# A change to a kernel

A Trainium2 kernel in raw Bass. Each change is traced through the code before it is run; then its result is given, and at the end why.

## The inputs

From the reference program:

~~~python
kernel_name = 'mk_prb_d1_jaxref_r4_dbcecd'
_drawn_inputs = setup_inputs
def setup_inputs(seed: int=0):
    np.random.seed(seed)
    _w = jnp.asarray
    def _L0_attn_setup():
        import jax, jax.numpy as jnp
        import numpy as np
        B, L, D_IN, D_OUT, H, WIN = (1, 512, 256, 256, 16, 64)
        D_H = D_OUT // H
        key = jax.random.key(seed)
        ks = jax.random.split(key, 5)
        s = 0.02
        return {'x': jax.random.normal(ks[0], (B, L, D_IN), dtype=jnp.float32), 'Wq': jax.random.normal(ks[1], (D_IN, D_OUT), dtype=jnp.float32) * s, 'Wk': jax.random.normal(ks[2], (D_IN, D_OUT), dtype=jnp.float32) * s, 'Wv': jax.random.normal(ks[3], (D_IN, D_OUT), dtype=jnp.float32) * s, 'Wo': jax.random.normal(ks[4], (D_OUT, D_IN), dtype=jnp.float32) * s}
    _L0_attn_in = _L0_attn_setup()
    def _L0_ffn_setup():
        import jax, jax.numpy as jnp
        import numpy as np
        EPS = 1e-06
        LN_EPS = 1e-05
        def _absmean_core(W):
            gamma = jnp.mean(jnp.abs(W)) + EPS
            Ws = W / gamma
            Wq = jnp.sign(Ws) * jnp.minimum(jnp.round(jnp.abs(Ws)), 1.0)
            return (Wq, gamma)
        @jax.custom_vjp
        def absmean(W):
            return _absmean_core(W)[0]
        def _absmean_fwd(W):
            Wq, gamma = _absmean_core(W)
            return (Wq, gamma)
        def _absmean_bwd(gamma, g):
            return (g / gamma,)
        absmean.defvjp(_absmean_fwd, _absmean_bwd)
        def layernorm(x, w, b, eps=LN_EPS):
            mu = jnp.mean(x, axis=-1, keepdims=True)
            var = jnp.mean((x - mu) ** 2, axis=-1, keepdims=True)
            return (x - mu) * jax.lax.rsqrt(var + eps) * w + b
        key = jax.random.key(seed)
        k1, k2, k3 = jax.random.split(key, 3)
        d, h = (256, 1024)
        B, T = (8, 512)
        return {'x': jax.random.normal(k1, (B, T, d), jnp.float32), 'W_fc': jax.random.normal(k2, (h, d), jnp.float32), 'ln_w': jnp.ones((h,), jnp.float32), 'ln_b': jnp.zeros((h,), jnp.float32), 'W_proj': jax.random.normal(k3, (d, h), jnp.float32)}
    _L0_ffn_in = _L0_ffn_setup()
    _d = {'L0_attn_x': _L0_attn_in['x'], 'L0_attn_Wq': _L0_attn_in['Wq'], 'L0_attn_Wk': _L0_attn_in['Wk'], 'L0_attn_Wv': _L0_attn_in['Wv'], 'L0_attn_Wo': _L0_attn_in['Wo'], 'L0_ffn_W_fc': _L0_ffn_in['W_fc'], 'L0_ffn_ln_w': _L0_ffn_in['ln_w'], 'L0_ffn_ln_b': _L0_ffn_in['ln_b'], 'L0_ffn_W_proj': _L0_ffn_in['W_proj']}
    _x0 = _d['L0_attn_x']
    _d['L0_attn_x'] = jax.random.normal(jax.random.fold_in(jax.random.key(seed), 1), (8, 512, 256), dtype=_x0.dtype)
    del _x0
    return _d
def setup_inputs(seed=0):
    import zlib
    import numpy as np
    out = dict(_drawn_inputs(seed))
    spreads = {'L0_ffn_ln_w': (1.0, 0.2), 'L0_ffn_ln_b': (0.0, 0.1)}
    factors = {'L0_attn_Wq': 8.0, 'L0_attn_Wk': 8.0, 'L0_attn_Wv': 8.0, 'L0_attn_Wo': 8.0}
    for name, (base, spread) in spreads.items():
        noise = np.random.default_rng([zlib.crc32(name.encode()), seed]).standard_normal(out[name].shape)
        drawn = base * np.exp(spread * noise) if base else spread * noise
        out[name] = jnp.asarray(drawn.astype(out[name].dtype))
    for name, factor in factors.items():
        out[name] = (out[name] * factor).astype(out[name].dtype)
    return out
~~~

## The kernel

This version passes the check below. Parts that the changes do not touch are left out, as marked.

~~~python
import concourse.bass as bass
from concourse import mybir
from contextlib import ExitStack
def attention_and_ternary_ffn(
    nc: bass.Bass,
    x: bass.AP,
    w_q: bass.AP,
    w_k: bass.AP,
    w_v: bass.AP,
    w_o: bass.AP,
    w_fc: bass.AP,
    ln_w: bass.AP,
    ln_b: bass.AP,
    w_proj: bass.AP,
    out: bass.AP,
):
    fp32 = mybir.dt.float32
    fp16 = mybir.dt.float16
    bf16 = mybir.dt.bfloat16
    u32 = mybir.dt.uint32
    ALU = mybir.AluOpType
    ACT = mybir.ActivationFunctionType
    AX = mybir.AxisListType
    P = 128
    NB, L, D = x.shape
    HID = w_fc.shape[1]
    H = 16
    DH = D // H
    W = 64
    NT = L // P
    KD = D // P
    NH = HID // P
    NF = NH // 2
    NJ = L // W
    NP = H // 2
    HALF = NJ // 2
    VC = 2 * DH + 1
    LN_EPS = 1e-5
    EPS = 1e-6
    NEG = -1e38
    SMALLEST = 2.0 ** -100
    ctx = ExitStack()
    with ctx:
        def sb(name, shape, dt):
            return ctx.enter_context(nc.sbuf_tensor(name, shape, dt))
        def sem(name):
            return ctx.enter_context(nc.semaphore(name))
# ... lines 48 to 54 left out
        lnw_s = sb("lnw_s", [P, NH], fp32)
# ... lines 56 to 85 left out
        gel = sb("gel", [P, NF, 2, L], fp32)
# ... lines 87 to 90 left out
        g_hi = sb("g_hi", [P, NH, L], fp16)
        g_lo = sb("g_lo", [P, NH, L], fp16)
        negmax = sb("negmax", [P, NJ, NP], fp32)
        mt = sb("mt", [4 * NP, 2, 3, P], bf16)
        mt_left = sb("mt_left", [4 * NP, 2, 2, P], fp32)
        shift = sb("shift", [P, NJ, NP * P], bf16)
        PB = 3
# ... lines 98 to 108 left out
        moments = sb("moments", [P, NT, 2], fp32)
        msq = sb("msq", [P, NT], fp32)
        var2 = sb("var2", [P, NT], fp32)
# ... lines 112 to 117 left out
        scratch = nc.dram_tensor("qk_scratch", [2, 2, D, L], fp16, kind="Internal").ap()
        big = [ctx.enter_context(nc.psum_tensor(f"big{i}", [P, 2, 512], fp32)) for i in range(3)]
        small = [ctx.enter_context(nc.psum_tensor(f"small{i}", [P, 512], fp32)) for i in range(2)]
        PER = {}
        def event(name, per, unit=1, ahead=0):
            PER[name] = (sem(name), per * unit, unit, per * unit if ahead else 0)
            return name
# ... lines 125 to 137 left out
        proj_done = event("proj_done", NT)
        st_done = event("st_done", NJ)
        pv_done = event("pv_done", NJ)
        ct_done = event("ct_done", 2)
        wo_done = event("wo_done", NT)
        xt_hi_ready = event("xt_hi_ready", 1)
        qk_hi_ready = event("qk_hi_ready", 2)
        v_hi_ready = event("v_hi_ready", 1)
        gelu_ready = event("gelu_ready", NF)
        square_ready = event("square_ready", NF)
        exp_ready = event("exp_ready", NJ)
        p_hi_ready = event("p_hi_ready", NJ, ahead=1)
        ct_hi_ready = event("ct_hi_ready", 2)
        xn_ready = event("xn_ready", 1)
# ... lines 152 to 154 left out
        v_ready = event("v_ready", 1)
        g_hi_ready = event("g_hi_ready", NH)
        g_ready = event("g_ready", NH)
        max_ready = event("max_ready", NJ, ahead=1)
        mt_ready = event("mt_ready", 2, ahead=1)
        halves_ready = event("halves_ready", 1)
        moments_ready = event("moments_ready", 1, ahead=1)
        var_ready = event("var_ready", 1)
        proj_added = event("proj_added", NT, ahead=1)
        ffn_ready = event("ffn_ready", NT)
        rden_ready = event("rden_ready", NJ)
        ctx_ready = event("ctx_ready", NJ, ahead=1)
        ct_ready = event("ct_ready", 2, ahead=1)
        y_ready = event("y_ready", NT, ahead=1)
        ln_step = event("ln_step", 2)
        back_step = event("back_step", 9)
        res_ready = event("res_ready", 1)
        rstd_ready = event("rstd_ready", 1)
        rstd2_ready = event("rstd2_ready", 1)
        SUMS = 2 * (NF - 1)
        sum_ready = event("sum_ready", SUMS)
        ON_POOL = (2, 5)
        p_lo_pool = event("p_lo_pool", len(ON_POOL))
        p_lo_dve = event("p_lo_dve", NJ - len(ON_POOL))
        w_loaded = sem("w_loaded")
        fc_loaded = sem("fc_loaded")
        ln_loaded = sem("ln_loaded")
        pool_const = sem("pool_const")
        consts_ready = sem("consts_ready")
        dve_pre = sem("dve_pre")
        red_ready = sem("red_ready")
# ... lines 186 to 188 left out
        csum_done = sem("csum_done")
        weights_ready = sem("weights_ready")
        proj_t_ready = sem("proj_t_ready")
        csum_ready = sem("csum_ready")
        def count(b, name, n):
            _, per, unit, start = PER[name]
            return b * per + (n * unit + start)
        def wait(eng, b, name, n):
            eng.wait_ge(PER[name][0], count(b, name, n))
        def sig(name):
            return PER[name][0], PER[name][2]
        def start_ahead(eng, *names):
            for name in names:
                eng.sem_inc(PER[name][0], PER[name][3])
        FRONT = [("xt", 0), ("qk", 0), ("qk", 1), ("v", 0), ("fc", 0), ("fc", 1), ("fc", 2), ("fc", 3)]
        BOTH = [("sa", 0), ("sa", 1), ("sa", 2), ("mom", 0), ("sa", 3), ("xt", 0), ("sa", 4), ("mt", 0),
                ("proj", 0), ("sa", 5), ("sa", 6), ("proj", 1), ("sa", 7), ("qk", 0), ("mt", 1), ("st", 0),
                ("st", 1), ("proj", 2), ("st", 2), ("pv", 0), ("st", 3), ("pv", 1), ("qk", 1), ("st", 4),
                ("pv", 2), ("st", 5), ("pv", 3), ("proj", 3), ("st", 6), ("pv", 4), ("ct", 0), ("st", 7),
                ("pv", 5), ("pv", 6), ("pv", 7), ("v", 0), ("fc", 0), ("fc", 1), ("ct", 1), ("fc", 2),
                ("wo", 0), ("wo", 1), ("fc", 3), ("wo", 2), ("wo", 3)]
        BACK = [j for j in BOTH if j not in FRONT]
        READ_OUT = {"xt": xt_ready, "qk": qk_ready, "v": v_ready, "fc": gelu_ready, "sa": max_ready,
                    "mt": mt_ready, "mom": moments_ready, "proj": proj_added, "st": p_hi_ready,
                    "pv": ctx_ready, "ct": ct_ready, "wo": y_ready}
        IN_BIG = ("xt", "qk", "v", "fc", "sa", "st")
        slot = {}
        for ring, is_big in ((big, True), (small, False)):
            for i, j in enumerate([j for j in BOTH if (j[0] in IN_BIG) == is_big]):
                slot[j] = ring[i % len(ring)]
        def wait_slot(eng, b, order, i):
# ... lines 220 to 224 left out
            elif order is not FRONT:
                backs = [j for j in BOTH if slot[j] is mine and j not in FRONT]
                fronts = [j for j in BOTH if slot[j] is mine and j in FRONT]
                kind, n = backs[-1]
                assert PER[READ_OUT[kind]][3]
# ... lines 230 to 235 left out
        def _(sp):
            def load_x(b):
                sp.dma_start(x_in[:], x[b].rearrange("(t p) d -> p t d", p=P)).then_inc(*sig(x_loaded))
            def write_scratch(b, s):
                for part, ready in enumerate((qk_hi_ready, qk_ready)):
                    wait(sp, b, ready, s + 1)
                    sp.dma_start(scratch[s, part].rearrange("(k p) n -> p k n", p=P),
                                 qk_split[:, s, :, part]).then_inc(*sig(scratch_written[s]))
# ... lines 244 to 257 left out
            def shift_values(b):
                for part, ready in enumerate((v_hi_ready, v_ready)):
                    wait(sp, b, ready, 1)
                    sp.dma_start(v_odd[0:W, part, 1:NT], v_even[W:P, part, 0:NT - 1]).then_inc(*sig(v_shifted))
                    sp.dma_start(v_odd[W:P, part], v_even[0:W, part]).then_inc(*sig(v_shifted))
            def load_shift(b, h):
                wait(sp, b, mt_ready, h + 1)
                for c in range(3):
                    sp.dma_start(shift[W + c:W + c + 1, h * HALF:(h + 1) * HALF, :], mt[:, h, c, :]).then_inc(
                        *sig(shift_loaded[h]))
            def store(b):
                for t in range(NT):
                    wait(sp, b, y_ready, t + 1)
                    sp.dma_start(out[b, t * P:(t + 1) * P, :], y_out[:, t]).then_inc(*sig(stored))
# ... lines 272 to 287 left out
            with sp.Fori(0, NB - 1) as b:
# ... lines 289 to 302 left out
                load_x(nxt)
                wait(sp, b, st_done, NJ)
                load_stacks(b + 1)
                shift_values(b + 1)
# ... lines 307 to 313 left out
        def _(pool):
            g = nc.gpsimd
            steps = [0]
            def step(ins):
                steps[0] += 1
                ins.then_inc(pool_const, 1)
                pool.wait_ge(pool_const, steps[0])
            def token_rstd(b):
                wait(pool, b, veps_ready, 1)
                g.tensor_tensor(rstd[:], veps[:], expo[:], ALU.pow).then_inc(*sig(rstd_ready))
            def hidden_rstd(b):
                wait(pool, b, var_ready, 1)
                g.tensor_tensor(rstd2[:], var2[:], expo[:], ALU.pow).then_inc(*sig(rstd2_ready))
            def residual(b):
                wait(pool, b, x_loaded, 1)
                wait(pool, b, proj_added, 0)
                g.tensor_tensor(res[:], x_in[:], csum[:, 1:2, :].broadcast_to([P, NT, D]), ALU.add).then_inc(
                    *sig(res_ready))
            def hidden_sums(b):
                for i in range(1, NF):
                    for kind, src, ready in ((0, gel, gelu_ready), (1, gsq, square_ready)):
                        wait(pool, b, ready, i + 1)
                        if i > 1:
                            wait(pool, b, sum_ready, 2 * (i - 1) + kind - 1)
                        first = src[:, 0] if i == 1 else gsum[:, kind]
                        g.tensor_tensor(gsum[:, kind], first, src[:, i], ALU.add).then_inc(*sig(sum_ready))
            def lower_part(b, j):
                wait(pool, b, p_hi_ready, j + 1)
                g.tensor_tensor(p_lo[:, j % PB], probs[:, j % PB], p_hi[:, j % PB], ALU.subtract).then_inc(
                    *sig(p_lo_pool))
            step(g.memset(ident[:], 0.0))
# ... lines 345 to 370 left out
            step(g.affine_select(out=sh, in_=sh, compare_op=ALU.not_equal, fill=1.0, base=0,
                                 pattern=[[0, NJ * H], [1, W]], channel_multiplier=-1))
            step(g.memset(q_stack[:].bitcast(u32), 0))
            step(g.memset(k_stack[:, :, 0:W].bitcast(u32), 0))
            step(g.memset(v_odd[0:W, :, 0], 0.0))
            step(g.memset(v_even[:, 0, :, :, 2 * DH:], 1.0))
            g.memset(v_even[:, 1, :, :, 2 * DH:], 0.0).then_inc(consts_ready, 1)
            pool.wait_ge(csum_ready, 1)
            residual(0)
            hidden_sums(0)
            with pool.Fori(0, NB - 1) as b:
                for v in [count(b, name, n) for name, n in (
                        (var_ready, 1), (p_hi_ready, ON_POOL[0] + 1), (p_hi_ready, ON_POOL[1] + 1))] + [
                        count(b + 1, name, n) for name, n in (
                            (veps_ready, 1), (x_loaded, 1), (proj_added, 0), (gelu_ready, 2), (gelu_ready, 3),
                            (gelu_ready, 4), (sum_ready, 1), (sum_ready, 2), (sum_ready, 3), (sum_ready, 4))]:
                    pool.compute_val(v)
                token_rstd(b + 1)
                hidden_rstd(b)
                for j in ON_POOL:
                    lower_part(b, j)
                residual(b + 1)
                hidden_sums(b + 1)
            last = NB - 1
            hidden_rstd(last)
            for j in ON_POOL:
                lower_part(last, j)
        @block.scalar
        def _(act):
            s = nc.scalar
            def xt_upper(b):
                wait(act, b, xt_done, 1)
                s.activation(xt_hi[:], slot["xt", 0][:], ACT.Copy).then_inc(*sig(xt_hi_ready))
            def qk_upper(b, i):
                wait(act, b, qk_done, i + 1)
                s.activation(qk_split[:, i, :, 0, :], slot["qk", i][:], ACT.Copy).then_inc(*sig(qk_hi_ready))
            def v_upper(b):
                wait(act, b, v_done, 1)
                s.activation(v_even[:, 0, :, :, 0:2 * DH],
                             slot["v", 0][:].rearrange("p k (t i d) -> p (k t) i d", i=NP, d=2 * DH),
                             ACT.Copy).then_inc(*sig(v_hi_ready))
            def gelu(b, i):
                wait(act, b, fc_done, i + 1)
                s.activation(gel[:, i], slot["fc", i][:], ACT.Gelu).then_inc(*sig(gelu_ready))
            def square(b, i):
                wait(act, b, gelu_ready, i + 1)
                s.activation(gsq[:, i], gel[:, i], ACT.Square).then_inc(*sig(square_ready))
            def exp(b, j):
                wait(act, b, st_done, j + 1)
                if j >= PB:
                    wait(act, b, pv_done, j - PB + 1)
                st = slot["st", j][:].rearrange("p a (u n) -> p (a u) n", n=P)
                s.activation(probs[:, j % PB], st, ACT.Exp, scale=exp_scale[:, 0:1]).then_inc(*sig(exp_ready))
                s.activation(p_hi[:, j % PB], st, ACT.Exp, scale=exp_scale[:, 0:1]).then_inc(*sig(p_hi_ready))
            def context_upper(b, h):
                wait(act, b, ct_done, h + 1)
                s.activation(ct_hi[:].rearrange("p u (j q) -> p j u q", q=W)[:, h * HALF:(h + 1) * HALF],
                             slot["ct", h][:].rearrange("p (j u q) -> p j u q", u=2, q=W),
                             ACT.Copy).then_inc(*sig(ct_hi_ready))
            def both(b, front, back):
                f = b + 1
                if front:
                    xt_upper(f)
                    qk_upper(f, 0)
                for j in range(4):
                    exp(b, j)
                if front:
                    qk_upper(f, 1)
                for j in range(4, 7):
                    exp(b, j)
                context_upper(b, 0)
                exp(b, 7)
                if front:
                    v_upper(f)
                    gelu(f, 0)
                    gelu(f, 1)
                context_upper(b, 1)
                if front:
                    square(f, 0)
                    square(f, 1)
                    gelu(f, 2)
                    square(f, 2)
                    gelu(f, 3)
                    square(f, 3)
            start_ahead(act, p_hi_ready)
            xt_upper(0)
            qk_upper(0, 0)
            qk_upper(0, 1)
            v_upper(0)
            for i in range(NF):
                gelu(0, i)
                square(0, i)
            with act.Fori(0, NB - 1) as b:
                both(b, True, True)
            both(NB - 1, False, True)
        @block.vector
        def _(dve):
            v = nc.vector
            pre = [0]
            def link_pre(ins):
                pre[0] += 1
                ins.then_inc(dve_pre, 1)
                dve.wait_ge(dve_pre, pre[0])
            def link(ins, b, name, n):
                ins.then_inc(*sig(name))
                wait(dve, b, name, n)
            def statistics(b):
                wait(dve, b, x_loaded, 1)
                for t in range(NT):
                    last = v.bn_stats(bn6[:, t], x_in[:, t])
                link(last, b, ln_step, 1)
                v.memset(veps[:], 0.0)
                for t in range(NT):
                    last = v.bn_aggr(mv[:, t], bn6[:, t])
                link(last, b, ln_step, 2)
                v.tensor_scalar(veps[:], mv[:, :, 1], LN_EPS, None, ALU.add).then_inc(*sig(veps_ready))
            def normalize(b):
                wait(dve, b, rstd_ready, 1)
                for t in range(NT):
                    last = v.tensor_scalar(xn[:, t], x_in[:, t], mv[:, t, 0:1], rstd[:, t:t + 1],
                                           ALU.subtract, ALU.mult)
                last.then_inc(*sig(xn_ready))
            def xt_lower(b):
                wait(dve, b, xt_hi_ready, 1)
                v.tensor_tensor(xt_lo[:], slot["xt", 0][:], xt_hi[:], ALU.subtract).then_inc(*sig(xt_ready))
            def qk_lower(b, i):
                wait(dve, b, qk_hi_ready, i + 1)
                v.tensor_tensor(qk_split[:, i, :, 1, :], slot["qk", i][:], qk_split[:, i, :, 0, :],
                                ALU.subtract).then_inc(*sig(qk_ready))
            def v_lower(b):
                wait(dve, b, v_hi_ready, 1)
                v.tensor_tensor(v_even[:, 1, :, :, 0:2 * DH],
                                slot["v", 0][:].rearrange("p k (t i d) -> p (k t) i d", i=NP, d=2 * DH),
                                v_even[:, 0, :, :, 0:2 * DH], ALU.subtract).then_inc(*sig(v_ready))
            def split_gelu(b, i):
                wait(dve, b, gelu_ready, i + 1)
                for a in range(2):
                    v.tensor_scalar(g_hi[:, 2 * i + a], gel[:, i, a], lnw_s[:, 2 * i + a:2 * i + a + 1], None,
                                    ALU.mult).then_inc(*sig(g_hi_ready))
                for a in range(2):
                    wait(dve, b, g_hi_ready, 2 * i + a + 1)
                    v.scalar_tensor_tensor(out=g_lo[:, 2 * i + a], in0=gel[:, i, a],
                                           scalar=lnw_s[:, 2 * i + a:2 * i + a + 1], in1=g_hi[:, 2 * i + a],
                                           op0=ALU.mult, op1=ALU.subtract).then_inc(*sig(g_ready))
            def maximum(b, j):
                wait(dve, b, sa_done, j + 1)
                v.tensor_reduce(negmax[:, j], slot["sa", j][:].rearrange("p a (u k) -> p (a u) k", k=P),
                                AX.X, ALU.max, negate=True).then_inc(*sig(max_ready))
            def split_maxima(b, h):
                wait(dve, b, mt_done, h + 1)
                row = slot["mt", h][0:4 * NP, 0:P]
                link(v.tensor_copy(mt[:, h, 0], row), b, back_step, 3 * (1 + h) + 1)
                link(v.tensor_tensor(mt_left[:, h, 0], row, mt[:, h, 0], ALU.subtract), b, back_step, 3 * (1 + h) + 2)
                link(v.tensor_copy(mt[:, h, 1], mt_left[:, h, 0]), b, back_step, 3 * (1 + h) + 3)
                v.tensor_tensor(mt[:, h, 2], mt_left[:, h, 0], mt[:, h, 1], ALU.subtract).then_inc(*sig(mt_ready))
            def add_halves(b):
                wait(dve, b, sum_ready, SUMS)
                v.tensor_tensor(gsum2[:], gsum[:, :, 0], gsum[:, :, 1], ALU.add).then_inc(*sig(halves_ready))
            def hidden_moments(b):
                wait(dve, b, mom_done, 1)
                v.tensor_scalar(moments[:], slot["mom", 0][:, 0:2 * NT].rearrange("p (t a) -> p t a", a=2),
                                1.0 / HID, None, ALU.mult).then_inc(*sig(moments_ready))
                wait(dve, b, moments_ready, 1)
                link(v.tensor_tensor(msq[:], moments[:, :, 0], moments[:, :, 0], ALU.mult), b, back_step, 1)
                link(v.tensor_tensor(var2[:], moments[:, :, 1], msq[:], ALU.subtract), b, back_step, 2)
                v.tensor_scalar(var2[:], var2[:], 0.0, LN_EPS, ALU.max, ALU.add).then_inc(*sig(var_ready))
            def hidden_scales(b):
                wait(dve, b, rstd2_ready, 1)
                v.tensor_scalar(rs2[:], rstd2[:], pow2[:, 4:5], None, ALU.mult)
                link(v.scalar_tensor_tensor(out=nrm2[:], in0=moments[:, :, 0], scalar=-1.0, in1=rstd2[:],
                                            op0=ALU.mult, op1=ALU.mult), b, back_step, 3)
            def add_projection(b, t):
                wait(dve, b, proj_done, t + 1)
                if t == 0:
                    wait(dve, b, res_ready, 1)
                v.scalar_tensor_tensor(out=y_tmp[:, t], in0=slot["proj", t][:, 0:D], scalar=rs2[:, t:t + 1],
                                       in1=res[:, t], op0=ALU.mult, op1=ALU.add).then_inc(*sig(proj_added))
                wait(dve, b, proj_added, t + 1)
                v.scalar_tensor_tensor(out=y_ffn[:, t], in0=csum[:, 0], scalar=nrm2[:, t:t + 1],
                                       in1=y_tmp[:, t], op0=ALU.mult, op1=ALU.add).then_inc(*sig(ffn_ready))
            def lower_part(b, j):
                if j not in ON_POOL:
                    wait(dve, b, p_hi_ready, j + 1)
                    v.tensor_tensor(p_lo[:, j % PB], probs[:, j % PB], p_hi[:, j % PB], ALU.subtract).then_inc(
                        *sig(p_lo_dve))
            def scale_context(b, j):
                wait(dve, b, pv_done, j + 1)
                pv = slot["pv", j][:, 0:NP * VC].rearrange("p (u c) -> p u c", c=VC)
                v.reciprocal(rden[:, j], pv[:, :, 2 * DH]).then_inc(*sig(rden_ready))
                wait(dve, b, rden_ready, j + 1)
                for a in range(2):
                    part = slice(a * W, (a + 1) * W)
                    last = v.tensor_tensor(ctxn[part, j], pv[part, :, a * DH:(a + 1) * DH],
                                           rden[part, j].unsqueeze(2).broadcast_to([W, NP, DH]), ALU.mult)
                last.then_inc(*sig(ctx_ready))
            def context_lower(b, h):
                wait(dve, b, ct_hi_ready, h + 1)
                v.tensor_tensor(ct_lo[:].rearrange("p u (j q) -> p j u q", q=W)[:, h * HALF:(h + 1) * HALF],
                                slot["ct", h][:].rearrange("p (j u q) -> p j u q", u=2, q=W),
                                ct_hi[:].rearrange("p u (j q) -> p j u q", q=W)[:, h * HALF:(h + 1) * HALF],
                                ALU.subtract).then_inc(*sig(ct_ready))
            def add_attention(b, t):
                wait(dve, b, wo_done, t + 1)
                if t == 0:
                    wait(dve, b, stored, 0)
                    wait(dve, b, ffn_ready, NT)
                v.scalar_tensor_tensor(out=y_out[:, t], in0=slot["wo", t][:, 0:D], scalar=attn_scale[:, 0:1],
                                       in1=y_ffn[:, t], op0=ALU.mult, op1=ALU.add).then_inc(*sig(y_ready))
            def both(b, front):
                f = b + 1
                if front:
                    statistics(f)
                maximum(b, 0)
                maximum(b, 1)
                add_halves(b)
                maximum(b, 2)
                if front:
                    wait(dve, b, xt_done, 1)
                    normalize(f)
                hidden_moments(b)
                maximum(b, 3)
                if front:
                    xt_lower(f)
                maximum(b, 4)
                hidden_scales(b)
                split_maxima(b, 0)
                add_projection(b, 0)
                maximum(b, 5)
                maximum(b, 6)
                add_projection(b, 1)
                maximum(b, 7)
                if front:
                    qk_lower(f, 0)
                split_maxima(b, 1)
                lower_part(b, 0)
                add_projection(b, 2)
                lower_part(b, 1)
                scale_context(b, 0)
                lower_part(b, 2)
                scale_context(b, 1)
                lower_part(b, 3)
                if front:
                    qk_lower(f, 1)
                scale_context(b, 2)
                lower_part(b, 4)
                scale_context(b, 3)
                add_projection(b, 3)
                lower_part(b, 5)
                scale_context(b, 4)
                lower_part(b, 6)
                context_lower(b, 0)
                scale_context(b, 5)
                lower_part(b, 7)
                scale_context(b, 6)
                scale_context(b, 7)
                if front:
                    v_lower(f)
                    split_gelu(f, 0)
                context_lower(b, 1)
                if front:
                    split_gelu(f, 1)
                add_attention(b, 0)
                add_attention(b, 1)
                if front:
                    split_gelu(f, 2)
                add_attention(b, 2)
                add_attention(b, 3)
                if front:
                    split_gelu(f, 3)
            start_ahead(dve, max_ready, mt_ready, moments_ready, proj_added, ctx_ready, ct_ready, y_ready)
            statistics(0)
            dve.wait_ge(w_loaded, 64)
            v.tensor_reduce(red[:, 0:4], w_raw.rearrange("p a k n -> p a (k n)"), AX.X, ALU.max,
                            apply_absolute_value=True)
            dve.wait_ge(ln_loaded, 32)
            v.tensor_reduce(red[:, 4:5], lnw[:], AX.X, ALU.max, apply_absolute_value=True).then_inc(red_ready, 1)
            normalize(0)
            dve.wait_ge(fc_loaded, 32)
            v.tensor_reduce(red[:, 5:6], fc_raw.rearrange("p k n -> p (k n)"), AX.X, ALU.add,
                            apply_absolute_value=True)
            v.tensor_reduce(red[:, 6:7], proj_raw.rearrange("p k n -> p (k n)"), AX.X, ALU.add,
                            apply_absolute_value=True).then_inc(red_ready, 1)
            dve.wait_ge(red_done, 1)
            link_pre(v.tensor_scalar(scaled[:, 0:5], redall[:, 0:5], SMALLEST, None, ALU.max))
            link_pre(v.tensor_scalar(pow2[:].bitcast(u32), scaled[:, 0:5].bitcast(u32), 0x7F800000, None,
                                     ALU.bitwise_and))
            link_pre(v.reciprocal(inv2[:], pow2[:]))
            v.tensor_scalar(exp_scale[:], pow2[:, 0:1], pow2[:, 1:2], DH ** -0.5, ALU.mult, ALU.mult)
            v.tensor_scalar(attn_scale[:], pow2[:, 2:3], pow2[:, 3:4], None, ALU.mult)
            v.tensor_scalar(lnw_s[:], lnw[:], inv2[:, 4:5], None, ALU.mult)
            for i in range(4):
                last = v.tensor_scalar(w_hi[:, i], w_raw[:, i], inv2[:, i:i + 1], None, ALU.mult)
            link_pre(last)
            for i in range(4):
                last = v.scalar_tensor_tensor(out=w_lo[:, i], in0=w_raw[:, i], scalar=inv2[:, i:i + 1],
                                              in1=w_hi[:, i], op0=ALU.mult, op1=ALU.subtract)
            last.then_inc(weights_ready, 1)
            xt_lower(0)
            dve.wait_ge(red_done, 2)
            link_pre(v.tensor_scalar(scaled[:, 5:7], redall[:, 5:7], 1.0 / (D * HID), EPS, ALU.mult, ALU.add))
            v.tensor_scalar(theta[:], scaled[:, 5:7], 0.5, None, ALU.mult)
            link_pre(v.tensor_scalar(ntheta[:], scaled[:, 5:7], -0.5, None, ALU.mult))
            bl = below.rearrange("p (k n) -> p k n", k=KD)
            link_pre(v.tensor_scalar(bl, fc_raw, ntheta[:, 0:1], None, ALU.is_lt))
            v.scalar_tensor_tensor(out=fc_t[:], in0=fc_raw, scalar=theta[:, 0:1], in1=bl,
                                   op0=ALU.is_gt, op1=ALU.subtract).then_inc(weights_ready, 1)
            qk_lower(0, 0)
            qk_lower(0, 1)
            dve.wait_ge(weights_ready, 2)
            bl = below.rearrange("p (k n) -> p k n", k=NH)
            link_pre(v.tensor_scalar(bl, proj_raw, ntheta[:, 1:2], None, ALU.is_lt))
            v.scalar_tensor_tensor(out=proj_t32, in0=proj_raw, scalar=theta[:, 1:2], in1=bl,
                                   op0=ALU.is_gt, op1=ALU.subtract).then_inc(proj_t_ready, 1)
            dve.wait_ge(proj_t_ready, 1)
            v.tensor_copy(proj_t[:], proj_t32).then_inc(weights_ready, 1)
            v_lower(0)
            dve.wait_ge(crow_done, 1)
            v.tensor_copy(crow[:], small[0][0:1, :]).then_inc(crow_ready, 1)
            dve.wait_ge(csum_done, 1)
            v.tensor_copy(csum[:].rearrange("p a n -> p (a n)"), small[1][:]).then_inc(csum_ready, 1)
            for i in range(NF):
                split_gelu(0, i)
            with dve.Fori(0, NB - 1) as b:
                both(b, True)
            both(NB - 1, False)
        @block.tensor
        def _(pe):
            mm = nc.tensor.matmul
            PARTS = ((0, 0), (0, 1), (1, 0))
            xt = (xt_hi, xt_lo)
            wt = (w_hi, w_lo)
            gt = (g_hi, g_lo)
            cts = (ct_hi, ct_lo)
            ps_hl = (p_hi, p_lo)
            def job(b, kind, n):
                ps = slot[kind, n]
                if kind == "xt":
                    wait(pe, b, xn_ready, 1)
                    for k in range(KD):
# ... lines 710 to 712 left out
                    last.then_inc(*sig(xt_done))
                elif kind == "qk":
                    if n == 0:
                        wait(pe, b, xt_ready, 1)
                    for m in range(KD):
                        i = 0
                        for k in range(KD):
                            for pw, px in PARTS:
                                last = mm(ps[:, m], wt[pw][:, n, k, m * P:(m + 1) * P], xt[px][:, k],
                                          start=(i == 0), stop=(i == 3 * KD - 1))
                                i += 1
                    last.then_inc(*sig(qk_done))
                elif kind == "v":
                    for t in range(NT):
                        i = 0
                        for k in range(KD):
                            for px, pw in PARTS:
                                last = mm(ps[:, t // 2, (t % 2) * D:(t % 2 + 1) * D],
                                          xt[px][:, k, t * P:(t + 1) * P], wt[pw][:, 2, k],
                                          start=(i == 0), stop=(i == 3 * KD - 1))
                                i += 1
# ... lines 734 to 786 left out
                elif kind == "pv":
                    if n in ON_POOL:
                        wait(pe, b, p_lo_pool, ON_POOL.index(n) + 1)
                    else:
                        wait(pe, b, p_lo_dve, n + 1 - sum(j < n for j in ON_POOL))
                    if n == 0:
                        wait(pe, b, v_shifted, 4)
# ... lines 794 to 814 left out
            def run(b, order):
                for i, (kind, n) in enumerate(order):
                    wait_slot(pe, b, order, i)
                    job(b + 1 if (kind, n) in FRONT and order is not FRONT else b, kind, n)
            pe.wait_ge(pool_const, 3)
            for i, (kind, n) in enumerate(FRONT):
                if kind == "qk" and n == 0:
                    pe.wait_ge(weights_ready, 1)
                if kind == "fc" and n == 0:
                    pe.wait_ge(weights_ready, 2)
                wait_slot(pe, 0, FRONT, i)
                job(0, kind, n)
# ... lines 827 to 833 left out
            pe.wait_ge(crow_ready, 1)
            mm(small[1][:], ones[0:1, :], crow[:], start=True, stop=True).then_inc(csum_done, 1)
            pe.wait_ge(csum_ready, 1)
            pe.wait_ge(weights_ready, 3)
            with pe.Fori(0, NB - 1) as b:
                run(b, BOTH)
            run(NB - 1, BACK)
_OUT_SHAPE = (8, 512, 256)
def kernel(**inputs):
# ... lines 843 to 847 left out
    def by_pair(w):
        return w.reshape(256, 8, 2, 16).transpose(0, 2, 3, 1).reshape(256, 256)
# ... lines 850 to 862 left out
    for name, a in laid.items():
        a = _np.ascontiguousarray(a)
        arrays[f"in_{name}"] = a
        args.append(nc.dram_tensor(f"in_{name}", a.shape, mybir.dt.from_np(a.dtype), kind="ExternalInput").ap())
    args.append(nc.dram_tensor("out_0", _OUT_SHAPE, mybir.dt.float32, kind="ExternalOutput").ap())
# ... lines 868 to 871 left out
~~~

## The check

Each version is built for the chip and then run in the instruction-level simulator with its race detector on. The run must end, and the outputs must be finite and agree with the reference within bounds. A version can fail by a data race, a semaphore race, a deadlock, NaN or inf, wrong values, a read of memory that it has not written, or a refusal by the build. The simulator fills memory that was never written with NaN and refuses most reads of bytes that still belong to an earlier tile.

## Change 1, to the kernel above

~~~diff
--- before.py
+++ after.py
@@ -173,7 +173,7 @@
         rstd2_ready = event("rstd2_ready", 1)
         SUMS = 2 * (NF - 1)
         sum_ready = event("sum_ready", SUMS)
-        ON_POOL = (2, 5)
+        ON_POOL = (1, 3, 5)
         p_lo_pool = event("p_lo_pool", len(ON_POOL))
         p_lo_dve = event("p_lo_dve", NJ - len(ON_POOL))
         w_loaded = sem("w_loaded")
@@ -201,12 +201,12 @@
             for name in names:
                 eng.sem_inc(PER[name][0], PER[name][3])
         FRONT = [("xt", 0), ("qk", 0), ("qk", 1), ("v", 0), ("fc", 0), ("fc", 1), ("fc", 2), ("fc", 3)]
-        BOTH = [("sa", 0), ("sa", 1), ("sa", 2), ("mom", 0), ("sa", 3), ("xt", 0), ("sa", 4), ("mt", 0),
-                ("proj", 0), ("sa", 5), ("sa", 6), ("proj", 1), ("sa", 7), ("qk", 0), ("mt", 1), ("st", 0),
-                ("st", 1), ("proj", 2), ("st", 2), ("pv", 0), ("st", 3), ("pv", 1), ("qk", 1), ("st", 4),
-                ("pv", 2), ("st", 5), ("pv", 3), ("proj", 3), ("st", 6), ("pv", 4), ("ct", 0), ("st", 7),
-                ("pv", 5), ("pv", 6), ("pv", 7), ("v", 0), ("fc", 0), ("fc", 1), ("ct", 1), ("fc", 2),
-                ("wo", 0), ("wo", 1), ("fc", 3), ("wo", 2), ("wo", 3)]
+        BOTH = [("sa", 0), ("sa", 1), ("sa", 2), ("sa", 3), ("xt", 0), ("sa", 4), ("mt", 0), ("qk", 0),
+                ("sa", 5), ("sa", 6), ("qk", 1), ("sa", 7), ("mom", 0), ("proj", 0), ("mt", 1), ("st", 0),
+                ("proj", 1), ("st", 1), ("st", 2), ("pv", 0), ("proj", 2), ("st", 3), ("pv", 1), ("st", 4),
+                ("pv", 2), ("proj", 3), ("st", 5), ("pv", 3), ("st", 6), ("pv", 4), ("st", 7), ("fc", 0),
+                ("pv", 5), ("fc", 1), ("pv", 6), ("ct", 0), ("pv", 7), ("v", 0), ("wo", 0), ("fc", 2),
+                ("wo", 1), ("ct", 1), ("fc", 3), ("wo", 2), ("wo", 3)]
         BACK = [j for j in BOTH if j not in FRONT]
         READ_OUT = {"xt": xt_ready, "qk": qk_ready, "v": v_ready, "fc": gelu_ready, "sa": max_ready,
                     "mt": mt_ready, "mom": moments_ready, "proj": proj_added, "st": p_hi_ready,
@@ -380,7 +380,7 @@
             hidden_sums(0)
             with pool.Fori(0, NB - 1) as b:
                 for v in [count(b, name, n) for name, n in (
-                        (var_ready, 1), (p_hi_ready, ON_POOL[0] + 1), (p_hi_ready, ON_POOL[1] + 1))] + [
+                        (var_ready, 1), *((p_hi_ready, j + 1) for j in ON_POOL))] + [
                         count(b + 1, name, n) for name, n in (
                             (veps_ready, 1), (x_loaded, 1), (proj_added, 0), (gelu_ready, 2), (gelu_ready, 3),
                             (gelu_ready, 4), (sum_ready, 1), (sum_ready, 2), (sum_ready, 3), (sum_ready, 4))]:
@@ -427,31 +427,37 @@
                 s.activation(ct_hi[:].rearrange("p u (j q) -> p j u q", q=W)[:, h * HALF:(h + 1) * HALF],
                              slot["ct", h][:].rearrange("p (j u q) -> p j u q", u=2, q=W),
                              ACT.Copy).then_inc(*sig(ct_hi_ready))
-            def both(b, front, back):
+            def gelu_upper(b, i):
+                wait(act, b, gelu_ready, i + 1)
+                for a in range(2):
+                    s.activation(g_hi[:, 2 * i + a], gel[:, i, a], ACT.Copy,
+                                 scale=lnw_s[:, 2 * i + a:2 * i + a + 1]).then_inc(*sig(g_hi_ready))
+            def both(b, front):
                 f = b + 1
+                gelu_upper(b, 2)
+                gelu_upper(b, 3)
                 if front:
                     xt_upper(f)
                     qk_upper(f, 0)
-                for j in range(4):
+                    qk_upper(f, 1)
+                for j in range(NJ):
                     exp(b, j)
                 if front:
-                    qk_upper(f, 1)
-                for j in range(4, 7):
-                    exp(b, j)
+                    gelu(f, 0)
                 context_upper(b, 0)
-                exp(b, 7)
-                if front:
+                if front:
+                    gelu(f, 1)
                     v_upper(f)
-                    gelu(f, 0)
-                    gelu(f, 1)
-                context_upper(b, 1)
-                if front:
                     square(f, 0)
                     square(f, 1)
                     gelu(f, 2)
+                context_upper(b, 1)
+                if front:
+                    gelu_upper(f, 0)
+                    gelu(f, 3)
                     square(f, 2)
-                    gelu(f, 3)
                     square(f, 3)
+                    gelu_upper(f, 1)
             start_ahead(act, p_hi_ready)
             xt_upper(0)
             qk_upper(0, 0)
@@ -460,9 +466,12 @@
             for i in range(NF):
                 gelu(0, i)
                 square(0, i)
+            act.wait_ge(weights_ready, 1)
+            gelu_upper(0, 0)
+            gelu_upper(0, 1)
             with act.Fori(0, NB - 1) as b:
-                both(b, True, True)
-            both(NB - 1, False, True)
+                both(b, True)
+            both(NB - 1, False)
         @block.vector
         def _(dve):
             v = nc.vector
@@ -502,13 +511,9 @@
                 v.tensor_tensor(v_even[:, 1, :, :, 0:2 * DH],
                                 slot["v", 0][:].rearrange("p k (t i d) -> p (k t) i d", i=NP, d=2 * DH),
                                 v_even[:, 0, :, :, 0:2 * DH], ALU.subtract).then_inc(*sig(v_ready))
-            def split_gelu(b, i):
-                wait(dve, b, gelu_ready, i + 1)
+            def gelu_lower(b, i):
+                wait(dve, b, g_hi_ready, 2 * i + 2)
                 for a in range(2):
-                    v.tensor_scalar(g_hi[:, 2 * i + a], gel[:, i, a], lnw_s[:, 2 * i + a:2 * i + a + 1], None,
-                                    ALU.mult).then_inc(*sig(g_hi_ready))
-                for a in range(2):
-                    wait(dve, b, g_hi_ready, 2 * i + a + 1)
                     v.scalar_tensor_tensor(out=g_lo[:, 2 * i + a], in0=gel[:, i, a],
                                            scalar=lnw_s[:, 2 * i + a:2 * i + a + 1], in1=g_hi[:, 2 * i + a],
                                            op0=ALU.mult, op1=ALU.subtract).then_inc(*sig(g_ready))
@@ -578,65 +583,61 @@
                                        in1=y_ffn[:, t], op0=ALU.mult, op1=ALU.add).then_inc(*sig(y_ready))
             def both(b, front):
                 f = b + 1
-                if front:
-                    statistics(f)
                 maximum(b, 0)
                 maximum(b, 1)
-                add_halves(b)
+                if front:
+                    statistics(f)
                 maximum(b, 2)
+                maximum(b, 3)
                 if front:
                     wait(dve, b, xt_done, 1)
                     normalize(f)
+                maximum(b, 4)
+                split_maxima(b, 0)
+                if front:
+                    xt_lower(f)
+                gelu_lower(b, 2)
+                maximum(b, 5)
+                if front:
+                    qk_lower(f, 0)
+                maximum(b, 6)
+                gelu_lower(b, 3)
+                if front:
+                    qk_lower(f, 1)
+                add_halves(b)
+                maximum(b, 7)
                 hidden_moments(b)
-                maximum(b, 3)
-                if front:
-                    xt_lower(f)
-                maximum(b, 4)
+                split_maxima(b, 1)
                 hidden_scales(b)
-                split_maxima(b, 0)
                 add_projection(b, 0)
-                maximum(b, 5)
-                maximum(b, 6)
+                lower_part(b, 0)
                 add_projection(b, 1)
-                maximum(b, 7)
-                if front:
-                    qk_lower(f, 0)
-                split_maxima(b, 1)
-                lower_part(b, 0)
+                lower_part(b, 2)
+                scale_context(b, 0)
                 add_projection(b, 2)
-                lower_part(b, 1)
-                scale_context(b, 0)
-                lower_part(b, 2)
                 scale_context(b, 1)
-                lower_part(b, 3)
-                if front:
-                    qk_lower(f, 1)
+                lower_part(b, 4)
                 scale_context(b, 2)
-                lower_part(b, 4)
+                add_projection(b, 3)
                 scale_context(b, 3)
-                add_projection(b, 3)
-                lower_part(b, 5)
+                lower_part(b, 6)
                 scale_context(b, 4)
-                lower_part(b, 6)
+                lower_part(b, 7)
+                scale_context(b, 5)
+                scale_context(b, 6)
                 context_lower(b, 0)
-                scale_context(b, 5)
-                lower_part(b, 7)
-                scale_context(b, 6)
                 scale_context(b, 7)
+                add_attention(b, 0)
                 if front:
                     v_lower(f)
-                    split_gelu(f, 0)
+                add_attention(b, 1)
+                if front:
+                    gelu_lower(f, 0)
                 context_lower(b, 1)
-                if front:
-                    split_gelu(f, 1)
-                add_attention(b, 0)
-                add_attention(b, 1)
-                if front:
-                    split_gelu(f, 2)
                 add_attention(b, 2)
                 add_attention(b, 3)
                 if front:
-                    split_gelu(f, 3)
+                    gelu_lower(f, 1)
             start_ahead(dve, max_ready, mt_ready, moments_ready, proj_added, ctx_ready, ct_ready, y_ready)
             statistics(0)
             dve.wait_ge(w_loaded, 64)
@@ -688,8 +689,8 @@
             v.tensor_copy(crow[:], small[0][0:1, :]).then_inc(crow_ready, 1)
             dve.wait_ge(csum_done, 1)
             v.tensor_copy(csum[:].rearrange("p a n -> p (a n)"), small[1][:]).then_inc(csum_ready, 1)
-            for i in range(NF):
-                split_gelu(0, i)
+            gelu_lower(0, 0)
+            gelu_lower(0, 1)
             with dve.Fori(0, NB - 1) as b:
                 both(b, True)
             both(NB - 1, False)
~~~

### Trace

1. Hunks in order.
 - `ON_POOL = (1, 3, 5)`: three blocks' lower parts go to the pool queue; `p_lo_pool` per becomes 3 and `p_lo_dve` per 5.
 - `BOTH` reordered: PE job order changes, and with it the ring assignment of `big` (3) and `small` (2).
 - Pool `compute_val` list: one more `p_hi_ready` count.
 - ACT: new `gelu_upper` writes `g_hi` from `gel`, with `lnw_s` as a per-partition scale, and increments `g_hi_ready`; `both` is reordered; the prologue gains `act.wait_ge(weights_ready, 1)` and two `gelu_upper` calls.
 - DVE: `split_gelu` becomes `gelu_lower`, which only writes `g_lo`.
 - DVE `both` reordered: `split_maxima(b, 0)` moves before `hidden_moments(b)`, and `hidden_scales(b)` after `split_maxima(b, 1)`.
 - DVE prologue: `gelu_lower(0, 0)` and `(0, 1)` replace four `split_gelu` calls.

2. `ON_POOL`. The PE waits `p_lo_dve` at `n + 1 - sum(j < n for j in ON_POOL)`: n=0 gives 1, n=2 gives 2, n=4 gives 3, n=6 gives 4, n=7 gives 5. DVE calls `lower_part` for 0, 2, 4, 6, 7 in that order, which makes five increments. Pool counts are 1, 2, 3 for blocks 1, 3, 5. Does pool block 3 overwrite `p_lo[:, 0]` while pv 0 reads it? Pool waits for `p_hi_ready` 4, and `exp(b, 3)` waits for `pv_done` 1 first. That closes block 3. Block 1 of the next batch reuses slot 1 from block 7; ACT has passed `context_upper(b, 1)`, whose `ct_done` comes after pv 7 on the PE, where the Trainium skill says matmuls complete in program order. That closes too.

3. Ring slots. Big order is sa0, sa1, sa2, sa3, xt, sa4, qk0, sa5, sa6, qk1, sa7, st0 to st7, fc0, fc1, v, fc2, fc3: 24 jobs over three buffers. So xt is in big1; qk0, qk1 and v in big0; fc0 and fc2 in big1; fc1 and fc3 in big2. The last back jobs are st7, st5 and st6, read out by `p_hi_ready`, which has `ahead=1`, so the printed assert holds. Small order has 21 jobs, ending with wo2 in small1 and wo3 in small0; `y_ready` has `ahead=1` as well. The middle of `wait_slot` is left out and is not guessed at. In the prologue, qk1 now shares a buffer with qk0: qk1 would need `qk_lower(0, 0)`, which follows ACT's `qk_upper(0, 0)` on qk0 alone. No circle shows there.

4. `gelu_upper` operands. ACT may take a `[128,1]` pointer scale, and `g_hi` is fp16 in SBUF, so the operands fit ScalarE. Is `lnw_s` written before the first read? DVE writes it, then `link_pre(last)` waits for a later DVE instruction, and the `w_lo` instruction increments `weights_ready` to 1. ACT waits `weights_ready >= 1` before `gelu_upper(0, 0)`. Closed by that wait.

5. `g_hi` counts. Prologue `gelu_upper(0, 0)` and `(0, 1)` bring `g_hi_ready` to 4; trip 0 begins with `(0, 2)` and `(0, 3)`, to 8; the trip's end does the next batch's first four, to 12. `gelu_lower(b, i)` waits at `8*b + 2*i + 2`: for b=0 these are 2, 4, 6, 8. They agree. Overwrite of `g_hi[:, 0]` for the next batch comes after `context_upper(b, 1)`, whose ct 1 follows proj 3 on the PE. Closed for the PE reader.

6. DVE `both` and the link semaphore. `link` is:
 `ins.then_inc(*sig(name))` then `wait(dve, b, name, n)`.
 `back_step = event("back_step", 9)` has `ahead=0`, so its start is 0 and `count(b, "back_step", n)` is `9*b + n`. The numbers are fixed in the helpers: `hidden_moments` uses 1 and 2, `hidden_scales` uses 3, and `split_maxima(b, h)` uses `3 * (1 + h) + 1` to `+ 3`, which is 4, 5, 6 for h=0 and 7, 8, 9 for h=1. Each link adds one, so the numbers are positions in the DVE's issue order.
 In the kernel before the change the order is `hidden_moments`, `hidden_scales`, `split_maxima(b, 0)`, `split_maxima(b, 1)`: values 1, 2, 3, 4 to 6, 7 to 9. Every wait is met by its own increment.

7. Does the new order keep those positions? New trip: `maximum(b, 4)`, `split_maxima(b, 0)`, and only much later `hidden_moments(b)`, `split_maxima(b, 1)`, `hidden_scales(b)`. No hunk renumbers the helpers. Trip b=0: `back_step` is 0 on entry, since the prologue uses `link_pre` on `dve_pre` and `link` on `ln_step` only. `link(v.tensor_copy(mt[:, h, 0], row), b, back_step, 3 * (1 + h) + 1)` raises `back_step` to 1, then the DVE waits for 4. The missing three increments are in `hidden_moments(0)` (two) and `hidden_scales(0)` (one), all later in the same DVE queue.

8. Can another engine supply them? Printed uses of `back_step` are all in the vector block, and no printed pool, ACT, PE or SP instruction signals it. `start_ahead(dve, ...)` does not list it. VectorE is strict FIFO, so nothing behind the wait can run. The DVE stays at value 1 against 4.

9. What the others do then. `mt_ready` for h=0 is never raised, so SP's `load_shift(0, 0)` cannot proceed. The DVE no longer does `xt_lower(1)` or `maximum(0, 5)`, so `xt_ready` and `max_ready` stop. ACT needs `qk_done`, and qk 0 on the PE waits for `xt_ready` of the next batch. All queues end waiting.

10. Could a different fault come earlier? The DVE must first reach `split_maxima(0, 0)`: `statistics(1)`, `normalize(1)` and `maximum(0, 0)` to `(0, 4)` need pool's `token_rstd(1)` and PE jobs up to mt 0, and no circle shows in those. The prologue's `gelu_upper` and `gelu_lower` are ordered by steps 4 and 5. The left-out parts of `job` and the SP loop cannot be checked for the moved qk jobs, but no printed line there shows a race before this point.

11. Weighing. The certain fault on every schedule is the wait for `back_step >= 4` after only one increment, in the first loop trip, on the queue that alone could add the rest. Any unseen hazard around the scratch writes is only possible. The forecast is a hang.

Verdict before the run: it deadlocks (chance of passing: 3 in 100).

### Result

The version deadlocked.

~~~text
DeadlockException: Deadlock detected!
simulate(): machine quiescent with 46 timeline(s) still parked — deadlock:
  core 0 I-1315: parked on SemWait { wait: SyncWait { sync_type: semaphore, id: 130, ant_name: Some("xt_ready"), wait_mode: sem_ge_reg, wait_value: None, wait_reg: Some("PE_tmp_1284") }, receive_overhead_ns: 29 }
  core 0 I-1333: parke
~~~

## Trying a fix

Steps 6 to 8 already found the cycle: `split_maxima(0, 0)` waits for `back_step` 4 after one increment. `PE_tmp_1284` names the PE stranded on `xt_ready`, whose `xt_lower(1)` lies behind that DVE wait; the rest of the message is cut. The waits need their new queue positions.

~~~diff
--- before.py
+++ after.py
@@ -525,7 +525,7 @@
                 wait(dve, b, mt_done, h + 1)
                 row = slot["mt", h][0:4 * NP, 0:P]
-                link(v.tensor_copy(mt[:, h, 0], row), b, back_step, 3 * (1 + h) + 1)
-                link(v.tensor_tensor(mt_left[:, h, 0], row, mt[:, h, 0], ALU.subtract), b, back_step, 3 * (1 + h) + 2)
-                link(v.tensor_copy(mt[:, h, 1], mt_left[:, h, 0]), b, back_step, 3 * (1 + h) + 3)
+                link(v.tensor_copy(mt[:, h, 0], row), b, back_step, 5 * h + 1)
+                link(v.tensor_tensor(mt_left[:, h, 0], row, mt[:, h, 0], ALU.subtract), b, back_step, 5 * h + 2)
+                link(v.tensor_copy(mt[:, h, 1], mt_left[:, h, 0]), b, back_step, 5 * h + 3)
                 v.tensor_tensor(mt[:, h, 2], mt_left[:, h, 0], mt[:, h, 1], ALU.subtract).then_inc(*sig(mt_ready))
             def add_halves(b):
@@ -537,6 +537,6 @@
                                 1.0 / HID, None, ALU.mult).then_inc(*sig(moments_ready))
                 wait(dve, b, moments_ready, 1)
-                link(v.tensor_tensor(msq[:], moments[:, :, 0], moments[:, :, 0], ALU.mult), b, back_step, 1)
-                link(v.tensor_tensor(var2[:], moments[:, :, 1], msq[:], ALU.subtract), b, back_step, 2)
+                link(v.tensor_tensor(msq[:], moments[:, :, 0], moments[:, :, 0], ALU.mult), b, back_step, 4)
+                link(v.tensor_tensor(var2[:], moments[:, :, 1], msq[:], ALU.subtract), b, back_step, 5)
                 v.tensor_scalar(var2[:], var2[:], 0.0, LN_EPS, ALU.max, ALU.add).then_inc(*sig(var_ready))
             def hidden_scales(b):
@@ -544,5 +544,5 @@
                 v.tensor_scalar(rs2[:], rstd2[:], pow2[:, 4:5], None, ALU.mult)
                 link(v.scalar_tensor_tensor(out=nrm2[:], in0=moments[:, :, 0], scalar=-1.0, in1=rstd2[:],
-                                            op0=ALU.mult, op1=ALU.mult), b, back_step, 3)
+                                            op0=ALU.mult, op1=ALU.mult), b, back_step, 9)
             def add_projection(b, t):
                 wait(dve, b, proj_done, t + 1)
~~~

The DVE order now gives 1 to 3 for `split_maxima(b, 0)`, 4 and 5 for `hidden_moments`, 6 to 8 for `split_maxima(b, 1)` and 9 for `hidden_scales`. Nine increments per trip still match the event, and each wait needs its own producer. The printed slot and block orders show no further circle. The risk is in left-out lines: what `wo` 0 waits for before `ct` 1, and how the earlier `qk` jobs meet the scratch loads. A pass is likelier than not. Chance of passing: 77 in 100.

The patched version passed the check.

The run confirms that the renumbered waits end the hang and that the left-out lines named as a risk raised no fault in the simulator; the patched version was not run on a chip. The patch cures the fault: each `link` again waits for its own increment, and nine per trip remain. It gives up no overlap and no part of the change. No other printed place needs mending. The three hunks were tested only together.

## Why change 1 failed

The deciding rule comes from the code. `link` increments `back_step` once and then waits for `9*b + n`, so each fixed `n` has to equal that link's position in the DVE's issue order. Before the change the order of the calls kept this: moments, scales, then the two `split_maxima`.

A chip would hang too, by the Trainium skill's account of unsatisfiable waits; not run.

The trace in hindsight. The forecast before the first run was right. Steps 6 and 7 decided it, by setting the numbers in the helpers against the new order of the calls. Step 9 named the PE's wait for `xt_ready`.

Step 3 left the middle of `wait_slot` open, and step 10 left `job` and the SP loop open around the moved qk jobs. The patched version keeps the new `BOTH`, `ON_POOL` and `gelu_upper`, so under the simulator those doubts raised no fault. That settles nothing about a chip.

To carry over. When a change reorders calls on one engine whose helpers wait on a shared semaphore at hard-coded counts, list the increments in the new issue order and compare each with its number. Too high a number hangs the queue when the missing increments lie behind the wait, and too low a number can be met before its own producer has finished, so it does not order that producer.
